# A change to a kernel

A Trainium2 kernel in Tile for eight cores. Each change is traced through the code before it is run; then its result is given, and at the end why.

## The inputs

From the reference program:

~~~python
kernel_name = 'mk_seq_preln_d1_jaxref_r4_77cb8c'
_drawn_inputs = setup_float32
def setup_float32(seed: int=0):
    np.random.seed(seed)
    _w = jnp.asarray
    def _L0_attn_setup():
        import jax, jax.numpy as jnp
        import numpy as np
        BLOCK = 64
        EPS = 1e-06
        def _silu(x):
            return x * jax.nn.sigmoid(x)
        key = jax.random.key(0)
        k1, k2, k3, k4 = jax.random.split(key, 4)
        embed_dim, hidden_dim = (512, 512)
        b, n, h = (2, 1024, 16)
        x = jax.random.normal(k1, (b, n, embed_dim), dtype=jnp.float32)
        slope_rate = jax.random.uniform(k2, (h, 1, 1), dtype=jnp.float32, minval=0.01, maxval=1.0)
        W_qkvu = jax.random.normal(k3, (4 * hidden_dim, embed_dim), dtype=jnp.float32) / np.sqrt(embed_dim)
        W_out = jax.random.normal(k4, (embed_dim, hidden_dim), dtype=jnp.float32) / np.sqrt(hidden_dim)
        return {'x': x, 'slope_rate': slope_rate, 'W_qkvu': W_qkvu, 'W_out': W_out}
    _L0_attn_in = _L0_attn_setup()
    def _L0_ffn_setup():
        import jax, jax.numpy as jnp
        import numpy as np
        HIDDEN = 512
        INTER = 1408
        B, S = (2, 512)
        def _ternary(key, shape):
            return jax.random.randint(key, shape, -1, 2).astype(jnp.float32)
        key = jax.random.key(0)
        ks = jax.random.split(key, 7)
        x = jax.random.normal(ks[0], (B, S, HIDDEN), dtype=jnp.float32)
        gate_w = _ternary(ks[1], (INTER, HIDDEN))
        up_w = _ternary(ks[2], (INTER, HIDDEN))
        down_w = _ternary(ks[3], (HIDDEN, INTER))
        gate_s = jax.random.uniform(ks[4], (INTER,), minval=0.01, maxval=0.1, dtype=jnp.float32)
        up_s = jax.random.uniform(ks[5], (INTER,), minval=0.01, maxval=0.1, dtype=jnp.float32)
        down_s = jax.random.uniform(ks[6], (HIDDEN,), minval=0.01, maxval=0.1, dtype=jnp.float32)
        return {'x': x, 'gate_w': gate_w, 'up_w': up_w, 'down_w': down_w, 'gate_s': gate_s, 'up_s': up_s, 'down_s': down_s}
    _L0_ffn_in = _L0_ffn_setup()
    _d = {'L0_attn_x': _L0_attn_in['x'], 'L0_attn_slope_rate': _L0_attn_in['slope_rate'], 'L0_attn_W_qkvu': _L0_attn_in['W_qkvu'], 'L0_attn_W_out': _L0_attn_in['W_out'], 'L0_ffn_gate_w': _L0_ffn_in['gate_w'], 'L0_ffn_up_w': _L0_ffn_in['up_w'], 'L0_ffn_down_w': _L0_ffn_in['down_w'], 'L0_ffn_gate_s': _L0_ffn_in['gate_s'], 'L0_ffn_up_s': _L0_ffn_in['up_s'], 'L0_ffn_down_s': _L0_ffn_in['down_s']}
    _x0 = _d['L0_attn_x']
    _d['L0_attn_x'] = jax.random.normal(jax.random.fold_in(jax.random.key(0), 1), (4, 1024, 512), dtype=_x0.dtype)
    del _x0
    return _d
def setup_float32(seed=0):
    import zlib
    import numpy as np
    out = dict(_drawn_inputs(seed))
    spreads = {}
    factors = {}
    for name, (base, spread) in spreads.items():
        noise = np.random.default_rng([zlib.crc32(name.encode()), seed]).standard_normal(out[name].shape)
        drawn = base * np.exp(spread * noise) if base else spread * noise
        out[name] = jnp.asarray(drawn.astype(out[name].dtype))
    for name, factor in factors.items():
        out[name] = (out[name] * factor).astype(out[name].dtype)
    return out
def setup_inputs():
    return {k: jnp.asarray(v).astype(jnp.bfloat16) for k, v in setup_float32(0).items()}
~~~

## The kernel

This version passes the check below.

~~~python
from contextlib import ExitStack
from concourse import bass, mybir
from concourse.libnrt import PhysicalAddress, logical_to_physical_core_id
from concourse.replica_groups import get_dma_mask_from_physical
BF = mybir.dt.bfloat16
F32 = mybir.dt.float32
ALU = mybir.AluOpType
ACT = mybir.ActivationFunctionType
POOL = mybir.EngineType.Pool
SP = mybir.EngineType.SP
ALL8 = ("core_a", "core_b", "hbm")
ARMS = 256
ENGINES = {mybir.EngineType.PE, mybir.EngineType.Activation, mybir.EngineType.DVE, POOL, SP}
def input_shard_spec():
    return {
        "L0_attn_x": (("core_a", "core_b"), "hbm", None),
        "L0_attn_W_out": (ALL8, None),
        "L0_ffn_gate_w": (None, ("core_b", "hbm")),
        "L0_ffn_up_w": (None, ("core_b", "hbm")),
        "L0_ffn_down_w": (ALL8, None),
        "L0_ffn_down_s": (ALL8,),
    }
def peer_of(arm, rank):
    logical = arm.logical - arm.logical % 8 + rank
    phys = logical_to_physical_core_id(logical, arm.node_id_4)
    return PhysicalAddress.from_phys(phys, arm.node_id_4)
def kernel(tc, ins, outs):
    nc = tc.nc
    out = outs[0]
    x_in = ins["L0_attn_x"]
    slope = ins["L0_attn_slope_rate"]
    wqkvu = ins["L0_attn_W_qkvu"]
    wout = ins["L0_attn_W_out"]
    gw, uw, dw = ins["L0_ffn_gate_w"], ins["L0_ffn_up_w"], ins["L0_ffn_down_w"]
    gs, us, ds_ = ins["L0_ffn_gate_s"], ins["L0_ffn_up_s"], ins["L0_ffn_down_s"]
    with ExitStack() as es:
        cp = es.enter_context(tc.sbuf_pool(name="const", bufs=1))
        wp = es.enter_context(tc.sbuf_pool(name="work", bufs=4))
        pp = es.enter_context(tc.psum_pool(name="pp", bufs=3))
        sp = es.enter_context(tc.psum_pool(name="sp", bufs=4))
        ap = es.enter_context(tc.psum_pool(name="ap", bufs=1))
        def ct(shape, dt, name, tag=None):
            return cp.tile(shape, dt, name=name, tag=tag or name)
        def ps(dt=F32, pool=pp):
            nm = {id(pp): "ps", id(sp): "sc", id(ap): "pa"}[id(pool)]
            return pool.tile([128, 512 if dt == F32 else 1024], dt, name=nm, tag=nm)
        ev1 = ct([128, 8, 512], BF, "ev1")
        ev2 = ct([128, 8, 1664], BF, "ev2")
        ev3 = ct([128, 8, 704], BF, "ev3")
        mine1 = ct([128, 512], BF, "mine1")
        mine2 = ct([128, 1664], BF, "mine2")
        mine3 = ct([128, 704], BF, "mine3")
        sin = ct([128, 128], BF, "sin")
        pieces = [(0, 0, 512), (1, 0, 512), (2, 0, 512), (3, 0, 256), (3, 256, 256)]
        gath = [ct([128, 8, n], BF, f"gath{i}") for i, (_, _, n) in enumerate(pieces)]
        nc.gpsimd.memset(sin[:], 0.0)
        cc = es.enter_context(
            tc.collective(
                replica_groups=[list(range(8))],
                shared_outs=[ev1[:], ev2[:], ev3[:], sin[:]] + [g[:] for g in gath],
                sems=4 + len(pieces),
            )
        )
        s_w1, s_w2, s_w3, s_st, *s_g = cc.sems
        es.enter_context(tc.manual_schedule(engines=ENGINES))
        groups = "R p f -> S p R f"
        slb = ct([128, 16], BF, "slb")
        nc.scalar.dma_start(
            slb[:], slope[:, :, :].rearrange("h a b -> (h a b)").partition_broadcast(128)
        )
        xs = ct([128, 4, 512], BF, "xs")
        xv = x_in[0].rearrange("(t p) f -> p t f", p=128)
        wk_n = ct([128, 4, 512], BF, "wk_n")
        wq_n = ct([128, 4, 512], BF, "wq_n")
        qview = wqkvu[0:512, :].rearrange("(m p) f -> p m f", p=128)
        kview = wqkvu[512:1024, :].rearrange("(m p) f -> p m f", p=128)
        for t0, t1 in ((0, 1), (1, 2), (2, 4)):
            nc.sync.dma_start(xs[:, t0:t1, :], xv[:, t0:t1, :])
        for h in range(2):
            nc.scalar.dma_start(wk_n[:, 2 * h : 2 * h + 2, :], kview[:, 2 * h : 2 * h + 2, :])
        vu = ct([128, 512], BF, "vu")
        gu_n = ct([128, 11, 128], BF, "gu_n")
        for arm in tc.SwitchCoreId([SP], n=ARMS):
            r = arm.logical % 8
            nc.sync.dma_start(vu[:], wqkvu[1024 + r * 128 : 1152 + r * 128, :])
            nc.sync.dma_start(gu_n[:], (gw if r < 4 else uw)[:, :].rearrange("(j p) f -> p j f", p=128))
        for h in range(2):
            nc.scalar.dma_start(wq_n[:, 2 * h : 2 * h + 2, :], qview[:, 2 * h : 2 * h + 2, :])
        wo_n = ct([64, 512], BF, "wo_n")
        dw_n = ct([64, 1408], BF, "dw_n")
        gus = ct([22, 128], BF, "gus")
        dsc = ct([64, 1], BF, "dsc")
        nc.sync.dma_start(wo_n[:], wout[:, :])
        nc.sync.dma_start(gus[0:11, :], gs[:].rearrange("(j p) -> j p", p=128))
        nc.sync.dma_start(gus[11:22, :], us[:].rearrange("(j p) -> j p", p=128))
        nc.sync.dma_start(dsc[:], ds_[:].unsqueeze(1))
        nc.sync.dma_start(dw_n[:], dw[:, :])
        ident = ct([128, 128], BF, "ident")
        nc.gpsimd.memset(ident[:], 0.0)
        nc.gpsimd.affine_select(
            out=ident[:], in_=ident[:], compare_op=ALU.not_equal, fill=1.0,
            base=0, pattern=[[-1, 128]], channel_multiplier=1,
        )
        nhalf = ct([128, 1], F32, "nhalf")
        nc.vector.memset(nhalf[:], -0.5)
        ones = ct([128, 1], BF, "ones")
        nc.vector.memset(ones[:], 1.0)
        warm = ct([128, 1], F32, "warm")
        nc.scalar.activation(warm[:], nhalf[:], ACT.Exp)
        idx = ct([128, 128], F32, "idx")
        nc.gpsimd.iota(idx[:], pattern=[[1, 128]], base=0, channel_multiplier=-1,
                       allow_small_or_imprecise_dtypes=True)
        mp1 = ct([128, 128], F32, "mp1")
        nc.gpsimd.iota(mp1[:], pattern=[[1, 128]], base=1, channel_multiplier=0,
                       allow_small_or_imprecise_dtypes=True)
        rem = ct([128, 1], F32, "rem")
        nc.gpsimd.iota(rem[:], pattern=[[1, 1]], base=-127, channel_multiplier=1,
                       allow_small_or_imprecise_dtypes=True)
        coff = ct([128, 4], F32, "coff")
        nc.gpsimd.iota(coff[:], pattern=[[128, 4]], base=0, channel_multiplier=0,
                       allow_small_or_imprecise_dtypes=True)
        arg = ct([128, 2592], F32, "arg")
        dec = ct([128, 2592], BF, "dec")
        nsl = ct([128, 16], F32, "nsl")
        nsp = ct([128, 4], F32, "nsp")
        nc.vector.tensor_scalar_max(idx[:], idx[:], 0.0)
        nc.vector.tensor_scalar_mul(nsl[:], slb[:], -1.0)
        nslv = nsl[:].rearrange("p (g j) -> p j g", j=4)
        def mask_arg(eng, h0, h1):
            eng.tensor_tensor(
                arg[:, h0 * 128 : h1 * 128].rearrange("p (h m) -> p h m", m=128),
                idx[:].unsqueeze(1).to_broadcast([128, h1 - h0, 128]),
                nsl[:, h0:h1].unsqueeze(2).to_broadcast([128, h1 - h0, 128]), ALU.mult)
        mask_arg(nc.vector, 0, 8)
        mask_arg(nc.gpsimd, 8, 16)
        for j in range(4):
            nc.vector.tensor_copy(nsp[32 * j : 32 * j + 32, :], nslv[32 * j : 32 * j + 32, j, :])
        nc.vector.tensor_tensor(
            arg[:, 2048:2560].rearrange("p (g m) -> p g m", g=4),
            mp1[:].unsqueeze(1).to_broadcast([128, 4, 128]),
            nsp[:].unsqueeze(2).to_broadcast([128, 4, 128]), ALU.mult)
        nc.vector.tensor_tensor(
            arg[:, 2560:2576].rearrange("p (c g) -> p c g", c=4),
            coff[:].unsqueeze(2).to_broadcast([128, 4, 4]),
            nsp[:].unsqueeze(1).to_broadcast([128, 4, 4]), ALU.mult)
        nc.vector.tensor_scalar(arg[:, 2576:2592], nsl[:], rem[:], -1.0, ALU.mult, ALU.mult)
        lamf = ct([128, 32], F32, "lamf")
        lam = lamf[:, 0:16].rearrange("p (c g) -> p c g", c=4)
        kdec = lamf[:, 16:32]
        mask = dec[:, 0:2048].rearrange("p (h m) -> p h m", m=128)
        qdec = dec[:, 2048:2560].rearrange("p (g m) -> p g m", g=4)
        nc.scalar.activation(dec[:, 0:1024], arg[:, 0:1024], ACT.Exp)
        nc.scalar.activation(dec[:, 2048:2560], arg[:, 2048:2560], ACT.Exp)
        nc.scalar.activation(lamf[:], arg[:, 2560:2592], ACT.Exp)
        def mask_tri(h0, h1):
            nc.gpsimd.affine_select(
                out=mask[:, h0:h1, :], in_=mask[:, h0:h1, :], compare_op=ALU.is_ge, fill=0.0,
                base=0, pattern=[[0, h1 - h0], [1, 128]], channel_multiplier=-1,
            )
        def transpose4(src, dst, eng, pool=None):
            p = ps(BF, pool or pp)
            for k in range(4):
                nc.tensor.transpose(
                    p[:, k * 128 : k * 128 + 128], src[:, k * 128 : k * 128 + 128], ident[:]
                )
            pv = p[:, 0:512].rearrange("p (k f) -> p k f", k=4)
            if eng == "v":
                nc.vector.tensor_copy(dst, pv)
            else:
                nc.scalar.copy(dst, pv)
        def rsqrt_eps(dst, src, eps):
            nc.gpsimd.tensor_scalar_add(dst, src, eps)
            nc.gpsimd.tensor_tensor(dst, dst, nhalf[:], ALU.pow)
        def ln_stats(src):
            st = wp.tile([128, 6], F32, name="st", tag="st")
            mv = wp.tile([128, 2], F32, name="mv", tag="mv")
            rs = wp.tile([128, 1], F32, name="rs", tag="rs")
            nc.vector.bn_stats(st[:], src)
            nc.vector.bn_aggr(mv[:], st[:])
            nc.vector.tensor_scalar_add(mv[:, 1:2], mv[:, 1:2], 1e-5)
            nc.gpsimd.tensor_tensor(rs[:], mv[:, 1:2], nhalf[:], ALU.pow)
            return mv, rs
        def ln_apply(src, mv, rs):
            xn = wp.tile([128, 512], BF, name="xn", tag="xn")
            nc.vector.tensor_scalar(xn[:], src, mv[:, 0:1], rs[:], ALU.subtract, ALU.mult)
            return xn
        xT = ct([128, 4, 512], BF, "xT")
        wkT = ct([128, 4, 512], BF, "wkT")
        wqT = ct([128, 4, 512], BF, "wqT")
        msl = [slice(m * 128, m * 128 + 128) for m in range(4)]
        st1 = [ln_stats(xs[:, t, :]) for t in range(2)]
        for m in range(2):
            transpose4(wk_n[:, m, :], wkT[:, :, msl[m]], "s", sp)
        nc.scalar.activation(dec[:, 1024:2048], arg[:, 1024:2048], ACT.Exp)
        warm2 = ct([128, 1], F32, "warm2")
        nc.scalar.activation(warm2[:], nhalf[:], ACT.Silu)
        for m in range(2, 4):
            transpose4(wk_n[:, m, :], wkT[:, :, msl[m]], "s", sp)
        xn = [ln_apply(xs[:, t, :], *st1[t]) for t in range(2)]
        for t in range(2):
            transpose4(xn[t], xT[:, :, msl[t]], "v")
        st1 = [ln_stats(xs[:, t, :]) for t in range(2, 4)]
        m1 = mine1[:].rearrange("p (k f) -> p k f", k=4)
        transpose4(vu, m1, "s")
        inc1 = cc.remote_dma_broadcast_einops(ev1[:], mine1[:], remote_sem=s_w1, repeat=groups)
        cc.wait_inc(s_w1, inc1, acquire=[ev1[:]])
        mask_tri(0, 8)
        mask_tri(8, 16)
        xn = [ln_apply(xs[:, t, :], *st1[t - 2]) for t in range(2, 4)]
        for t in range(2, 4):
            transpose4(xn[t - 2], xT[:, :, msl[t]], "v")
        for m in range(4):
            transpose4(wq_n[:, m, :], wqT[:, :, msl[m]], "sv"[m % 2], sp)
        kT = ct([128, 4, 512], BF, "kT")
        qT = ct([128, 4, 512], BF, "qT")
        qd = ct([128, 4, 512], BF, "qd")
        uT = ct([128, 4, 512], BF, "uT", "wq_n")
        vN = ct([128, 4, 512], BF, "vN")
        kd = ct([128, 4, 512], BF, "kd")
        for g in range(4):
            p = ps()
            for k in range(4):
                nc.tensor.matmul(p[:], lhsT=wkT[:, k, msl[g]], rhs=xT[:, k, :],
                                 start=k == 0, stop=k == 3)
            nc.scalar.activation(kT[:, g, :], p[:], ACT.Silu)
        gusT = ct([128, 22], F32, "gusT")
        dsf = ct([64, 1], F32, "dsf")
        def share2():
            p = ps()
            for k in range(4):
                nc.tensor.matmul(p[:, k * 64 : k * 64 + 64], lhsT=wo_n[:, msl[k]],
                                 rhs=ident[0:64, 0:64], start=True, stop=True)
            nc.scalar.copy(mine2[:, 1408:1664], p[:, 0:256])
            for j0, j1 in ((0, 6), (6, 11)):
                p = ps(BF)
                for j in range(j0, j1):
                    nc.tensor.transpose(p[:, (j - j0) * 128 : (j - j0) * 128 + 128],
                                        gu_n[:, j, :], ident[:])
                nc.vector.tensor_copy(mine2[:, j0 * 128 : j1 * 128], p[:, 0 : (j1 - j0) * 128])
            inc2 = cc.remote_dma_broadcast_einops(ev2[:], mine2[:], remote_sem=s_w2, repeat=groups)
            cc.wait_inc(s_w2, inc2, acquire=[ev2[:]])
        def share3():
            p = ps(BF)
            nc.tensor.transpose(p[:, 0:22], gus[:], ident[0:22, 0:22])
            nc.vector.tensor_copy(gusT[:], p[:, 0:22])
            nc.vector.tensor_copy(dsf[:], dsc[:])
            dd = ct([64, 64], BF, "dd")
            nc.vector.tensor_scalar_mul(dd[:], ident[0:64, 0:64], dsf[:, 0:1])
            for j0, j1 in ((0, 8), (8, 11)):
                p = ps()
                for j in range(j0, j1):
                    nc.tensor.matmul(p[:, (j - j0) * 64 : (j - j0) * 64 + 64],
                                     lhsT=dw_n[:, j * 128 : j * 128 + 128],
                                     rhs=dd[:], start=True, stop=True)
                nc.scalar.copy(mine3[:, j0 * 64 : j1 * 64], p[:, 0 : (j1 - j0) * 64])
        def send3():
            inc3 = cc.remote_dma_broadcast_einops(ev3[:], mine3[:], remote_sem=s_w3, repeat=groups)
            cc.wait_inc(s_w3, inc3, acquire=[ev3[:]])
        P = [None] * 16
        def q_scores(g):
            p = ps()
            for k in range(4):
                nc.tensor.matmul(p[:], lhsT=wqT[:, k, msl[g]], rhs=xT[:, k, :],
                                 start=k == 0, stop=k == 3)
            nc.scalar.activation(qT[:, g, :], p[:], ACT.Silu)
            nc.gpsimd.tensor_tensor(
                qd[:, g, :].rearrange("p (c m) -> p c m", c=4),
                qT[:, g, :].rearrange("p (c m) -> p c m", c=4),
                qdec[:, g, :].unsqueeze(1).to_broadcast([128, 4, 128]), ALU.mult)
        def scores(g):
            banks = [ps(pool=sp) for _ in range(4)]
            for c in range(4):
                for j in range(4):
                    sl_ = slice(32 * j, 32 * j + 32)
                    nc.tensor.matmul(banks[j][:, msl[c]], lhsT=kT[sl_, g, msl[c]],
                                     rhs=qT[sl_, g, msl[c]], start=True, stop=True)
            for j in range(4):
                pt = cp.tile([128, 4, 128], BF, name="P", tag=f"P{4 * g + j}")
                src = banks[j][:].rearrange("p (c m) -> p c m", c=4)
                if j % 2:
                    raw = wp.tile([128, 4, 128], BF, name="raw", tag="raw", bufs=2)
                    nc.scalar.copy(raw[:], src)
                    src = raw[:]
                nc.vector.tensor_tensor(
                    pt[:], src, mask[:, 4 * g + j, :].unsqueeze(1).to_broadcast([128, 4, 128]),
                    ALU.mult)
                P[4 * g + j] = pt
        q_scores(0)
        share2()
        scores(0)
        q_scores(1)
        scores(1)
        for t in range(4):
            p = ps()
            for k in range(4):
                nc.tensor.matmul(p[:], lhsT=xT[:, k, msl[t]], rhs=ev1[:, 0:4, msl[k]],
                                 start=k == 0, stop=k == 3)
            nc.scalar.copy(vN[:, t, :], p[:])
        for t in range(4):
            p = ps(BF)
            for g in range(4):
                nc.tensor.transpose(p[:, msl[g]], kT[:, g, msl[t]], ident[:])
            nc.vector.tensor_tensor(
                kd[:, t, :].rearrange("p (h d) -> p h d", h=16),
                p[:, 0:512].rearrange("p (h d) -> p h d", h=16),
                kdec.unsqueeze(2).to_broadcast([128, 16, 32]), ALU.mult)
        pa = ps(pool=ap)
        L = ct([128, 4, 128], F32, "L")
        fs = ct([128, 128], BF, "fs")
        tmp = ct([128, 128], F32, "tmp")
        nc.gpsimd.memset(L[:, 0, :], 0.0)
        def b3(a):
            return a.rearrange("p (g e) -> p g e", g=4)
        def states(c):
            for g in range(4):
                for j in range(4):
                    h = 4 * g + j
                    nc.tensor.matmul(
                        pa[32 * j : 32 * j + 32, c * 128 + g * 32 : c * 128 + g * 32 + 32],
                        lhsT=kd[:, c, h * 32 : h * 32 + 32], rhs=vN[:, c, h * 32 : h * 32 + 32],
                        start=True, stop=True)
        for c in range(4):
            states(c)
        nc.vector.tensor_copy(L[:, 1, :], pa[:, msl[0]])
        lam1 = lam[:, 1, :].unsqueeze(2).to_broadcast([128, 4, 32])
        for c in range(1, 4):
            nc.vector.tensor_tensor(b3(tmp[:]), b3(L[:, c, :]), lam1, ALU.mult)
            dst = L[:, c + 1, :] if c < 3 else fs[:]
            nc.vector.tensor_tensor(dst, tmp[:], pa[:, msl[c]], ALU.add)
        for arm in tc.SwitchCoreId([POOL], n=ARMS):
            r = arm.logical % 8
            if r % 2 == 0:
                to = peer_of(arm, r + 1)
                cc.remote_dma(sin[:], fs[:], remote_sem=s_st, pid=to.pnc, routing_id=to.rid,
                              dma_engine_mask=get_dma_mask_from_physical(arm.pa.phys, to.phys))
            else:
                cc.wait_inc(s_st, 16, acquire=[sin[:]])
        for g in (2, 3):
            q_scores(g)
            scores(g)
        share3()
        send3()
        for g in range(4):
            p = ps()
            for k in range(4):
                nc.tensor.matmul(p[:], lhsT=ev1[:, 4 + g, msl[k]], rhs=xT[:, k, :],
                                 start=k == 0, stop=k == 3)
            nc.scalar.copy(uT[:, g, :], p[:])
        S = ct([128, 4, 128], F32, "S")
        Sb = ct([128, 4, 128], BF, "Sb")
        nc.vector.tensor_tensor(
            S[:].rearrange("p c (g e) -> p c g e", g=4),
            b3(sin[:]).unsqueeze(1).to_broadcast([128, 4, 4, 32]),
            lam.unsqueeze(3).to_broadcast([128, 4, 4, 32]), ALU.mult)
        nc.vector.tensor_tensor(Sb[:], S[:], L[:], ALU.add)
        uo = ct([128, 4, 512], BF, "uo", "wkT")
        osq = ct([128, 4, 512], BF, "osq", "kd")
        x1 = ct([128, 4, 512], F32, "x1")
        x2T = ct([128, 4, 512], BF, "x2T", "wqT")
        po = [ps(pool=sp) for _ in range(4)]
        def av(c):
            for g in range(4):
                for j in range(4):
                    h = 4 * g + j
                    nc.tensor.matmul(po[c][32 * j : 32 * j + 32, msl[g]],
                                     lhsT=vN[:, c, h * 32 : h * 32 + 32], rhs=P[h][:, c, :],
                                     start=g == 0, stop=False)
        def inter(c):
            for g in range(4):
                for j in range(4):
                    sl_ = slice(32 * j, 32 * j + 32)
                    nc.tensor.matmul(po[c][sl_, msl[g]],
                                     lhsT=Sb[sl_, c, g * 32 : g * 32 + 32], rhs=qd[sl_, g, msl[c]],
                                     start=False, stop=g == 3,
                                     tile_position=(32 * j, 32 * j))
            pv = po[c][:].rearrange("p (g m) -> p g m", g=4)
            nc.scalar.activation(osq[:, :, msl[c]], pv, ACT.Square)
            nc.vector.tensor_tensor(uo[:, :, msl[c]], pv, uT[:, :, msl[c]], ALU.mult)
        rmss = [None] * 4
        def rms(t):
            pr = ps(pool=ap)
            for g in range(4):
                nc.tensor.matmul(pr[:, 0:1], lhsT=osq[:, g, msl[t]], rhs=ones[:],
                                 start=g == 0, stop=g == 3)
            r = wp.tile([128, 1], F32, name="rms", tag="rms")
            nc.vector.tensor_scalar(r[:], pr[:, 0:1], 1.0 / 512, 1e-6, ALU.mult, ALU.add)
            nc.gpsimd.tensor_tensor(r[:], r[:], nhalf[:], ALU.pow)
            rmss[t] = r
        lnd = [None] * 4
        def outproj(t):
            p = ps()
            for g in range(4):
                nc.tensor.matmul(p[:], lhsT=uo[:, g, msl[t]],
                                 rhs=ev2[:, :, 1408 + g * 64 : 1408 + g * 64 + 64],
                                 start=g == 0, stop=g == 3)
            nc.vector.scalar_tensor_tensor(x1[:, t, :], p[:], rmss[t][:], xs[:, t, :],
                                           ALU.mult, ALU.add)
            mv, rs = ln_stats(x1[:, t, :])
            lnd[t] = (mv, rs)
        def ln2(t):
            lnd[t] = ln_apply(x1[:, t, :], *lnd[t])
        def trans2(t):
            transpose4(lnd[t], x2T[:, :, msl[t]], "s")
        for c in range(4):
            av(c)
        inter(0)
        inter(1)
        rms(0)
        rms(1)
        outproj(0)
        outproj(1)
        inter(2)
        ln2(0)
        inter(3)
        ln2(1)
        trans2(0)
        trans2(1)
        hd = ct([128, 11, 512], BF, "hd")
        def gate_up(half, j):
            hs = slice(half * 256, half * 256 + 256)
            p = ps(pool=sp)
            for w in range(2):
                for k in range(4):
                    nc.tensor.matmul(p[:, w * 256 : w * 256 + 256],
                                     lhsT=ev2[:, 4 * w + k, j * 128 : j * 128 + 128],
                                     rhs=x2T[:, k, hs], start=k == 0, stop=k == 3)
            sg = wp.tile([128, 256], BF, name="sg", tag="sg")
            nc.scalar.activation(sg[:], p[:, 0:256], ACT.Silu, scale=gusT[:, j : j + 1])
            nc.vector.scalar_tensor_tensor(hd[:, j, hs], p[:, 256:512], gusT[:, 11 + j : 12 + j],
                                           sg[:], ALU.mult, ALU.mult)
        ov = out[:, :, :].rearrange("b (h t p) f -> p t (b h) f", h=2, t=4)
        def down(i):
            t, c0, n = pieces[i]
            p = ps()
            for j in range(11):
                nc.tensor.matmul(p[:, 0:n], lhsT=hd[:, j, msl[t]],
                                 rhs=ev3[:, c0 // 64 : (c0 + n) // 64, j * 64 : j * 64 + 64],
                                 start=j == 0, stop=j == 10)
            y = wp.tile([128, n], BF, name="y", tag=f"y{i}", bufs=1)
            nc.vector.tensor_tensor(y[:], p[:, 0:n], x1[:, t, c0 : c0 + n], ALU.add)
            for arm in tc.SwitchCoreId([POOL, SP], n=ARMS):
                r = arm.logical % 8
                to = peer_of(arm, 0)
                if r != 0:
                    cc.remote_dma(gath[i][:, r, :], y[:], remote_sem=s_g[i], pid=to.pnc,
                                  routing_id=to.rid,
                                  dma_engine_mask=get_dma_mask_from_physical(arm.pa.phys, to.phys))
                else:
                    n_in = 0
                    for q in range(1, 8):
                        n_in += bin(get_dma_mask_from_physical(
                            peer_of(arm, q).phys, arm.pa.phys)).count("1")
                    cc.wait_inc(s_g[i], n_in, acquire=[gath[i][:]])
                    nc.sync.dma_start(ov[:, t, 0, c0 : c0 + n], y[:])
                    nc.sync.dma_start(ov[:, t, 1:8, c0 : c0 + n], gath[i][:, 1:8, :])
        for j in range(11):
            gate_up(0, j)
            if j == 1:
                rms(2)
                outproj(2)
            elif j == 2:
                rms(3)
                outproj(3)
                ln2(2)
            elif j == 4:
                ln2(3)
            elif j == 6:
                trans2(2)
            elif j == 8:
                trans2(3)
        down(0)
        down(1)
        for j in range(11):
            gate_up(1, j)
        down(2)
        down(3)
        down(4)
~~~

## The check

Each version is built for the chip and then run in the instruction-level simulator with its race detector on. The run must end, and the outputs must be finite and agree with the reference within bounds. A version can fail by a data race, a semaphore race, a deadlock, NaN or inf, wrong values, a read of memory that it has not written, or a refusal by the build. The simulator fills memory that was never written with NaN and refuses most reads of bytes that still belong to an earlier tile. Tile gives a tile its slot at its first write; tiles of one tag take their slots in the order in which the code first writes them, while other ready work may be reordered; a deadlock over slots is found when the kernel is built. The race detector takes semaphore waits and drains, with what follows from them, as order. Queue order serves between TensorE's matmuls and transposes, except in the row-tile case below; on another engine it does not order a compute instruction's write after an earlier compute instruction's read, whatever the distance. It also counts as data races, when nothing orders them, two engines on one PSUM bank and 32-partition quadrant, reads included; two matmuls from different row tiles of one tiling mode into one bank and quadrant; and two Pool instructions in which different Q7 cores both read or both write the same 16 partitions, the cores being counted from each operand's start partition. A wait on an engine's compute instruction covers its earlier compute instructions. Most reads of SBUF or PSUM bytes last written under another tensor's name are refused, padding included.

## Change 1, to the kernel above

~~~diff
--- before.py
+++ after.py
@@ -64,6 +64,12 @@
         s_w1, s_w2, s_w3, s_st, *s_g = cc.sems
         es.enter_context(tc.manual_schedule(engines=ENGINES))
         groups = "R p f -> S p R f"
+        nhalf = ct([128, 1], F32, "nhalf")
+        nc.vector.memset(nhalf[:], -0.5)
+        ones = ct([128, 1], BF, "ones")
+        nc.vector.memset(ones[:], 1.0)
+        warm = ct([128, 1], F32, "warm")
+        nc.scalar.activation(warm[:], nhalf[:], ACT.Exp)
         slb = ct([128, 16], BF, "slb")
         nc.scalar.dma_start(
             slb[:], slope[:, :, :].rearrange("h a b -> (h a b)").partition_broadcast(128)
@@ -80,105 +86,101 @@
             nc.scalar.dma_start(wk_n[:, 2 * h : 2 * h + 2, :], kview[:, 2 * h : 2 * h + 2, :])
         vu = ct([128, 512], BF, "vu")
         gu_n = ct([128, 11, 128], BF, "gu_n")
-        for arm in tc.SwitchCoreId([SP], n=ARMS):
-            r = arm.logical % 8
-            nc.sync.dma_start(vu[:], wqkvu[1024 + r * 128 : 1152 + r * 128, :])
-            nc.sync.dma_start(gu_n[:], (gw if r < 4 else uw)[:, :].rearrange("(j p) f -> p j f", p=128))
-        for h in range(2):
-            nc.scalar.dma_start(wq_n[:, 2 * h : 2 * h + 2, :], qview[:, 2 * h : 2 * h + 2, :])
         wo_n = ct([64, 512], BF, "wo_n")
         dw_n = ct([64, 1408], BF, "dw_n")
         gus = ct([22, 128], BF, "gus")
         dsc = ct([64, 1], BF, "dsc")
+        for arm in tc.SwitchCoreId([SP], n=ARMS):
+            r = arm.logical % 8
+            nc.sync.dma_start(vu[:], wqkvu[1024 + r * 128 : 1152 + r * 128, :])
+            nc.sync.dma_start(wq_n[:], qview)
+            nc.sync.dma_start(gu_n[:], (gw if r < 4 else uw)[:, :].rearrange("(j p) f -> p j f", p=128))
         nc.sync.dma_start(wo_n[:], wout[:, :])
+        nc.sync.dma_start(dsc[:], ds_[:].unsqueeze(1))
+        nc.sync.dma_start(dw_n[:], dw[:, :])
         nc.sync.dma_start(gus[0:11, :], gs[:].rearrange("(j p) -> j p", p=128))
         nc.sync.dma_start(gus[11:22, :], us[:].rearrange("(j p) -> j p", p=128))
-        nc.sync.dma_start(dsc[:], ds_[:].unsqueeze(1))
-        nc.sync.dma_start(dw_n[:], dw[:, :])
         ident = ct([128, 128], BF, "ident")
         nc.gpsimd.memset(ident[:], 0.0)
         nc.gpsimd.affine_select(
             out=ident[:], in_=ident[:], compare_op=ALU.not_equal, fill=1.0,
             base=0, pattern=[[-1, 128]], channel_multiplier=1,
         )
-        nhalf = ct([128, 1], F32, "nhalf")
-        nc.vector.memset(nhalf[:], -0.5)
-        ones = ct([128, 1], BF, "ones")
-        nc.vector.memset(ones[:], 1.0)
-        warm = ct([128, 1], F32, "warm")
-        nc.scalar.activation(warm[:], nhalf[:], ACT.Exp)
         idx = ct([128, 128], F32, "idx")
         nc.gpsimd.iota(idx[:], pattern=[[1, 128]], base=0, channel_multiplier=-1,
                        allow_small_or_imprecise_dtypes=True)
+        nc.gpsimd.tensor_scalar_max(idx[:], idx[:], 0.0)
         mp1 = ct([128, 128], F32, "mp1")
         nc.gpsimd.iota(mp1[:], pattern=[[1, 128]], base=1, channel_multiplier=0,
                        allow_small_or_imprecise_dtypes=True)
         rem = ct([128, 1], F32, "rem")
-        nc.gpsimd.iota(rem[:], pattern=[[1, 1]], base=-127, channel_multiplier=1,
+        nc.gpsimd.iota(rem[:], pattern=[[1, 1]], base=127, channel_multiplier=-1,
                        allow_small_or_imprecise_dtypes=True)
         coff = ct([128, 4], F32, "coff")
         nc.gpsimd.iota(coff[:], pattern=[[128, 4]], base=0, channel_multiplier=0,
                        allow_small_or_imprecise_dtypes=True)
-        arg = ct([128, 2592], F32, "arg")
-        dec = ct([128, 2592], BF, "dec")
+        arg = ct([128, 1552], F32, "arg")
+        dec = ct([128, 16, 128], BF, "dec")
+        qdec = ct([128, 4, 128], BF, "qdec")
         nsl = ct([128, 16], F32, "nsl")
         nsp = ct([128, 4], F32, "nsp")
-        nc.vector.tensor_scalar_max(idx[:], idx[:], 0.0)
+        lamf = ct([128, 16], F32, "lamf")
+        lam = lamf[:].rearrange("p (c g) -> p c g", c=4)
+        kdec = ct([128, 16], F32, "kdec")
+        mask = dec[:]
         nc.vector.tensor_scalar_mul(nsl[:], slb[:], -1.0)
         nslv = nsl[:].rearrange("p (g j) -> p j g", j=4)
-        def mask_arg(eng, h0, h1):
-            eng.tensor_tensor(
-                arg[:, h0 * 128 : h1 * 128].rearrange("p (h m) -> p h m", m=128),
+        for h in range(8):
+            nc.scalar.activation(mask[:, h, :], idx[:], ACT.Exp, scale=nsl[:, h : h + 1])
+        def mask_arg(h0, h1):
+            nc.gpsimd.tensor_tensor(
+                arg[:, (h0 - 8) * 128 : (h1 - 8) * 128].rearrange("p (h m) -> p h m", m=128),
                 idx[:].unsqueeze(1).to_broadcast([128, h1 - h0, 128]),
                 nsl[:, h0:h1].unsqueeze(2).to_broadcast([128, h1 - h0, 128]), ALU.mult)
-        mask_arg(nc.vector, 0, 8)
-        mask_arg(nc.gpsimd, 8, 16)
-        for j in range(4):
-            nc.vector.tensor_copy(nsp[32 * j : 32 * j + 32, :], nslv[32 * j : 32 * j + 32, j, :])
-        nc.vector.tensor_tensor(
-            arg[:, 2048:2560].rearrange("p (g m) -> p g m", g=4),
-            mp1[:].unsqueeze(1).to_broadcast([128, 4, 128]),
-            nsp[:].unsqueeze(2).to_broadcast([128, 4, 128]), ALU.mult)
-        nc.vector.tensor_tensor(
-            arg[:, 2560:2576].rearrange("p (c g) -> p c g", c=4),
-            coff[:].unsqueeze(2).to_broadcast([128, 4, 4]),
-            nsp[:].unsqueeze(1).to_broadcast([128, 4, 4]), ALU.mult)
-        nc.vector.tensor_scalar(arg[:, 2576:2592], nsl[:], rem[:], -1.0, ALU.mult, ALU.mult)
-        lamf = ct([128, 32], F32, "lamf")
-        lam = lamf[:, 0:16].rearrange("p (c g) -> p c g", c=4)
-        kdec = lamf[:, 16:32]
-        mask = dec[:, 0:2048].rearrange("p (h m) -> p h m", m=128)
-        qdec = dec[:, 2048:2560].rearrange("p (g m) -> p g m", g=4)
-        nc.scalar.activation(dec[:, 0:1024], arg[:, 0:1024], ACT.Exp)
-        nc.scalar.activation(dec[:, 2048:2560], arg[:, 2048:2560], ACT.Exp)
-        nc.scalar.activation(lamf[:], arg[:, 2560:2592], ACT.Exp)
+        def mask_exp(h0, h1):
+            nc.scalar.activation(mask[:, h0:h1, :],
+                                 arg[:, (h0 - 8) * 128 : (h1 - 8) * 128].rearrange("p (h m) -> p h m", m=128),
+                                 ACT.Exp)
         def mask_tri(h0, h1):
             nc.gpsimd.affine_select(
                 out=mask[:, h0:h1, :], in_=mask[:, h0:h1, :], compare_op=ALU.is_ge, fill=0.0,
                 base=0, pattern=[[0, h1 - h0], [1, 128]], channel_multiplier=-1,
             )
+        def decay_args():
+            for j in range(4):
+                nc.gpsimd.tensor_copy(nsp[32 * j : 32 * j + 32, :], nslv[32 * j : 32 * j + 32, j, :])
+            nc.gpsimd.tensor_tensor(
+                arg[:, 1024:1536].rearrange("p (g m) -> p g m", g=4),
+                mp1[:].unsqueeze(1).to_broadcast([128, 4, 128]),
+                nsp[:].unsqueeze(2).to_broadcast([128, 4, 128]), ALU.mult)
+            nc.gpsimd.tensor_tensor(
+                arg[:, 1536:1552].rearrange("p (c g) -> p c g", c=4),
+                coff[:].unsqueeze(2).to_broadcast([128, 4, 4]),
+                nsp[:].unsqueeze(1).to_broadcast([128, 4, 4]), ALU.mult)
+        def decay_exps():
+            nc.scalar.activation(qdec[:].rearrange("p g m -> p (g m)"), arg[:, 1024:1536], ACT.Exp)
+            nc.scalar.activation(lamf[:], arg[:, 1536:1552], ACT.Exp)
+            nc.scalar.activation(kdec[:], nsl[:], ACT.Exp, scale=rem[:])
+        def evac(eng, dst, src):
+            if eng == "v":
+                nc.vector.tensor_copy(dst, src)
+            else:
+                nc.scalar.copy(dst, src)
         def transpose4(src, dst, eng, pool=None):
             p = ps(BF, pool or pp)
             for k in range(4):
                 nc.tensor.transpose(
                     p[:, k * 128 : k * 128 + 128], src[:, k * 128 : k * 128 + 128], ident[:]
                 )
-            pv = p[:, 0:512].rearrange("p (k f) -> p k f", k=4)
-            if eng == "v":
-                nc.vector.tensor_copy(dst, pv)
-            else:
-                nc.scalar.copy(dst, pv)
-        def rsqrt_eps(dst, src, eps):
-            nc.gpsimd.tensor_scalar_add(dst, src, eps)
-            nc.gpsimd.tensor_tensor(dst, dst, nhalf[:], ALU.pow)
+            evac(eng, dst, p[:, 0:512].rearrange("p (k f) -> p k f", k=4))
         def ln_stats(src):
             st = wp.tile([128, 6], F32, name="st", tag="st")
             mv = wp.tile([128, 2], F32, name="mv", tag="mv")
             rs = wp.tile([128, 1], F32, name="rs", tag="rs")
             nc.vector.bn_stats(st[:], src)
             nc.vector.bn_aggr(mv[:], st[:])
-            nc.vector.tensor_scalar_add(mv[:, 1:2], mv[:, 1:2], 1e-5)
-            nc.gpsimd.tensor_tensor(rs[:], mv[:, 1:2], nhalf[:], ALU.pow)
+            nc.gpsimd.tensor_scalar_add(rs[:], mv[:, 1:2], 1e-5)
+            nc.gpsimd.tensor_tensor(rs[:], rs[:], nhalf[:], ALU.pow)
             return mv, rs
         def ln_apply(src, mv, rs):
             xn = wp.tile([128, 512], BF, name="xn", tag="xn")
@@ -188,43 +190,61 @@
         wkT = ct([128, 4, 512], BF, "wkT")
         wqT = ct([128, 4, 512], BF, "wqT")
         msl = [slice(m * 128, m * 128 + 128) for m in range(4)]
-        st1 = [ln_stats(xs[:, t, :]) for t in range(2)]
+        mask_arg(8, 12)
+        s1 = [None] * 4
+        s1[0] = ln_stats(xs[:, 0, :])
+        s1[1] = ln_stats(xs[:, 1, :])
+        xn0 = ln_apply(xs[:, 0, :], *s1[0])
+        transpose4(wk_n[:, 0, :], wkT[:, :, msl[0]], "s", sp)
+        transpose4(wk_n[:, 1, :], wkT[:, :, msl[1]], "s", sp)
+        mask_exp(8, 12)
+        transpose4(xn0, xT[:, :, msl[0]], "s")
+        s1[2] = ln_stats(xs[:, 2, :])
+        xn1 = ln_apply(xs[:, 1, :], *s1[1])
+        transpose4(wk_n[:, 2, :], wkT[:, :, msl[2]], "s", sp)
+        transpose4(wk_n[:, 3, :], wkT[:, :, msl[3]], "s", sp)
+        s1[3] = ln_stats(xs[:, 3, :])
+        transpose4(xn1, xT[:, :, msl[1]], "v")
+        m1 = mine1[:].rearrange("p (k f) -> p k f", k=4)
+        transpose4(vu, m1, "s")
+        mask_arg(12, 16)
+        decay_args()
+        inc1 = cc.remote_dma_broadcast_einops(ev1[:], mine1[:], remote_sem=s_w1, repeat=groups)
+        cc.wait_inc(s_w1, inc1, acquire=[ev1[:]])
+        xn2 = ln_apply(xs[:, 2, :], *s1[2])
+        transpose4(xn2, xT[:, :, msl[2]], "v")
+        xn3 = ln_apply(xs[:, 3, :], *s1[3])
         for m in range(2):
-            transpose4(wk_n[:, m, :], wkT[:, :, msl[m]], "s", sp)
-        nc.scalar.activation(dec[:, 1024:2048], arg[:, 1024:2048], ACT.Exp)
+            transpose4(wq_n[:, m, :], wqT[:, :, msl[m]], "v", sp)
+        transpose4(xn3, xT[:, :, msl[3]], "v")
+        mask_exp(12, 16)
+        decay_exps()
         warm2 = ct([128, 1], F32, "warm2")
         nc.scalar.activation(warm2[:], nhalf[:], ACT.Silu)
         for m in range(2, 4):
-            transpose4(wk_n[:, m, :], wkT[:, :, msl[m]], "s", sp)
-        xn = [ln_apply(xs[:, t, :], *st1[t]) for t in range(2)]
-        for t in range(2):
-            transpose4(xn[t], xT[:, :, msl[t]], "v")
-        st1 = [ln_stats(xs[:, t, :]) for t in range(2, 4)]
-        m1 = mine1[:].rearrange("p (k f) -> p k f", k=4)
-        transpose4(vu, m1, "s")
-        inc1 = cc.remote_dma_broadcast_einops(ev1[:], mine1[:], remote_sem=s_w1, repeat=groups)
-        cc.wait_inc(s_w1, inc1, acquire=[ev1[:]])
-        mask_tri(0, 8)
-        mask_tri(8, 16)
-        xn = [ln_apply(xs[:, t, :], *st1[t - 2]) for t in range(2, 4)]
-        for t in range(2, 4):
-            transpose4(xn[t - 2], xT[:, :, msl[t]], "v")
-        for m in range(4):
-            transpose4(wq_n[:, m, :], wqT[:, :, msl[m]], "sv"[m % 2], sp)
+            transpose4(wq_n[:, m, :], wqT[:, :, msl[m]], "v", sp)
+        for h in range(0, 16, 4):
+            mask_tri(h, h + 4)
         kT = ct([128, 4, 512], BF, "kT")
         qT = ct([128, 4, 512], BF, "qT")
         qd = ct([128, 4, 512], BF, "qd")
         uT = ct([128, 4, 512], BF, "uT", "wq_n")
         vN = ct([128, 4, 512], BF, "vN")
         kd = ct([128, 4, 512], BF, "kd")
-        for g in range(4):
+        def proj(w, dst, g):
             p = ps()
             for k in range(4):
-                nc.tensor.matmul(p[:], lhsT=wkT[:, k, msl[g]], rhs=xT[:, k, :],
+                nc.tensor.matmul(p[:], lhsT=w[:, k, msl[g]], rhs=xT[:, k, :],
                                  start=k == 0, stop=k == 3)
-            nc.scalar.activation(kT[:, g, :], p[:], ACT.Silu)
+            nc.scalar.activation(dst[:, g, :], p[:], ACT.Silu)
+        def qdecay(g):
+            nc.gpsimd.tensor_tensor(
+                qd[:, g, :].rearrange("p (c m) -> p c m", c=4),
+                qT[:, g, :].rearrange("p (c m) -> p c m", c=4),
+                qdec[:, g, :].unsqueeze(1).to_broadcast([128, 4, 128]), ALU.mult)
         gusT = ct([128, 22], F32, "gusT")
         dsf = ct([64, 1], F32, "dsf")
+        dd = ct([64, 64], BF, "dd")
         def share2():
             p = ps()
             for k in range(4):
@@ -236,16 +256,13 @@
                 for j in range(j0, j1):
                     nc.tensor.transpose(p[:, (j - j0) * 128 : (j - j0) * 128 + 128],
                                         gu_n[:, j, :], ident[:])
-                nc.vector.tensor_copy(mine2[:, j0 * 128 : j1 * 128], p[:, 0 : (j1 - j0) * 128])
+                nc.scalar.copy(mine2[:, j0 * 128 : j1 * 128], p[:, 0 : (j1 - j0) * 128])
             inc2 = cc.remote_dma_broadcast_einops(ev2[:], mine2[:], remote_sem=s_w2, repeat=groups)
             cc.wait_inc(s_w2, inc2, acquire=[ev2[:]])
         def share3():
             p = ps(BF)
             nc.tensor.transpose(p[:, 0:22], gus[:], ident[0:22, 0:22])
-            nc.vector.tensor_copy(gusT[:], p[:, 0:22])
-            nc.vector.tensor_copy(dsf[:], dsc[:])
-            dd = ct([64, 64], BF, "dd")
-            nc.vector.tensor_scalar_mul(dd[:], ident[0:64, 0:64], dsf[:, 0:1])
+            nc.scalar.copy(gusT[:], p[:, 0:22])
             for j0, j1 in ((0, 8), (8, 11)):
                 p = ps()
                 for j in range(j0, j1):
@@ -257,16 +274,6 @@
             inc3 = cc.remote_dma_broadcast_einops(ev3[:], mine3[:], remote_sem=s_w3, repeat=groups)
             cc.wait_inc(s_w3, inc3, acquire=[ev3[:]])
         P = [None] * 16
-        def q_scores(g):
-            p = ps()
-            for k in range(4):
-                nc.tensor.matmul(p[:], lhsT=wqT[:, k, msl[g]], rhs=xT[:, k, :],
-                                 start=k == 0, stop=k == 3)
-            nc.scalar.activation(qT[:, g, :], p[:], ACT.Silu)
-            nc.gpsimd.tensor_tensor(
-                qd[:, g, :].rearrange("p (c m) -> p c m", c=4),
-                qT[:, g, :].rearrange("p (c m) -> p c m", c=4),
-                qdec[:, g, :].unsqueeze(1).to_broadcast([128, 4, 128]), ALU.mult)
         def scores(g):
             banks = [ps(pool=sp) for _ in range(4)]
             for c in range(4):
@@ -285,25 +292,44 @@
                     pt[:], src, mask[:, 4 * g + j, :].unsqueeze(1).to_broadcast([128, 4, 128]),
                     ALU.mult)
                 P[4 * g + j] = pt
-        q_scores(0)
-        share2()
-        scores(0)
-        q_scores(1)
-        scores(1)
-        for t in range(4):
+        def vproj(t):
             p = ps()
             for k in range(4):
                 nc.tensor.matmul(p[:], lhsT=xT[:, k, msl[t]], rhs=ev1[:, 0:4, msl[k]],
                                  start=k == 0, stop=k == 3)
             nc.scalar.copy(vN[:, t, :], p[:])
-        for t in range(4):
+        def kdecay(t):
             p = ps(BF)
             for g in range(4):
                 nc.tensor.transpose(p[:, msl[g]], kT[:, g, msl[t]], ident[:])
             nc.vector.tensor_tensor(
                 kd[:, t, :].rearrange("p (h d) -> p h d", h=16),
                 p[:, 0:512].rearrange("p (h d) -> p h d", h=16),
-                kdec.unsqueeze(2).to_broadcast([128, 16, 32]), ALU.mult)
+                kdec[:].unsqueeze(2).to_broadcast([128, 16, 32]), ALU.mult)
+        proj(wkT, kT, 0)
+        proj(wqT, qT, 0)
+        proj(wkT, kT, 1)
+        scores(0)
+        qdecay(0)
+        proj(wqT, qT, 1)
+        share2()
+        proj(wkT, kT, 2)
+        scores(1)
+        qdecay(1)
+        nc.gpsimd.tensor_copy(dsf[:], dsc[:])
+        nc.gpsimd.tensor_scalar_mul(dd[:], ident[0:64, 0:64], dsf[:, 0:1])
+        proj(wqT, qT, 2)
+        proj(wkT, kT, 3)
+        vproj(0)
+        scores(2)
+        qdecay(2)
+        kdecay(0)
+        vproj(1)
+        kdecay(1)
+        vproj(2)
+        kdecay(2)
+        vproj(3)
+        kdecay(3)
         pa = ps(pool=ap)
         L = ct([128, 4, 128], F32, "L")
         fs = ct([128, 128], BF, "fs")
@@ -319,6 +345,8 @@
                         pa[32 * j : 32 * j + 32, c * 128 + g * 32 : c * 128 + g * 32 + 32],
                         lhsT=kd[:, c, h * 32 : h * 32 + 32], rhs=vN[:, c, h * 32 : h * 32 + 32],
                         start=True, stop=True)
+        proj(wqT, qT, 3)
+        qdecay(3)
         for c in range(4):
             states(c)
         nc.vector.tensor_copy(L[:, 1, :], pa[:, msl[0]])
@@ -335,17 +363,18 @@
                               dma_engine_mask=get_dma_mask_from_physical(arm.pa.phys, to.phys))
             else:
                 cc.wait_inc(s_st, 16, acquire=[sin[:]])
-        for g in (2, 3):
-            q_scores(g)
-            scores(g)
+        scores(3)
+        def uproj(half, g):
+            hs = slice(half * 256, half * 256 + 256)
+            p = ps()
+            for k in range(4):
+                nc.tensor.matmul(p[:, 0:256], lhsT=ev1[:, 4 + g, msl[k]], rhs=xT[:, k, hs],
+                                 start=k == 0, stop=k == 3)
+            nc.scalar.mul(uT[:, g, hs], p[:, 0:256], 512.0 ** 0.5)
+        for g in range(4):
+            uproj(0, g)
         share3()
         send3()
-        for g in range(4):
-            p = ps()
-            for k in range(4):
-                nc.tensor.matmul(p[:], lhsT=ev1[:, 4 + g, msl[k]], rhs=xT[:, k, :],
-                                 start=k == 0, stop=k == 3)
-            nc.scalar.copy(uT[:, g, :], p[:])
         S = ct([128, 4, 128], F32, "S")
         Sb = ct([128, 4, 128], BF, "Sb")
         nc.vector.tensor_tensor(
@@ -375,6 +404,8 @@
                                      tile_position=(32 * j, 32 * j))
             pv = po[c][:].rearrange("p (g m) -> p g m", g=4)
             nc.scalar.activation(osq[:, :, msl[c]], pv, ACT.Square)
+        def gated(c):
+            pv = po[c][:].rearrange("p (g m) -> p g m", g=4)
             nc.vector.tensor_tensor(uo[:, :, msl[c]], pv, uT[:, :, msl[c]], ALU.mult)
         rmss = [None] * 4
         def rms(t):
@@ -383,7 +414,7 @@
                 nc.tensor.matmul(pr[:, 0:1], lhsT=osq[:, g, msl[t]], rhs=ones[:],
                                  start=g == 0, stop=g == 3)
             r = wp.tile([128, 1], F32, name="rms", tag="rms")
-            nc.vector.tensor_scalar(r[:], pr[:, 0:1], 1.0 / 512, 1e-6, ALU.mult, ALU.add)
+            nc.vector.tensor_scalar_add(r[:], pr[:, 0:1], 512e-6)
             nc.gpsimd.tensor_tensor(r[:], r[:], nhalf[:], ALU.pow)
             rmss[t] = r
         lnd = [None] * 4
@@ -393,40 +424,54 @@
                 nc.tensor.matmul(p[:], lhsT=uo[:, g, msl[t]],
                                  rhs=ev2[:, :, 1408 + g * 64 : 1408 + g * 64 + 64],
                                  start=g == 0, stop=g == 3)
+            return p
+        def resid(t, p):
             nc.vector.scalar_tensor_tensor(x1[:, t, :], p[:], rmss[t][:], xs[:, t, :],
                                            ALU.mult, ALU.add)
-            mv, rs = ln_stats(x1[:, t, :])
-            lnd[t] = (mv, rs)
+        def stats2(t):
+            lnd[t] = ln_stats(x1[:, t, :])
         def ln2(t):
             lnd[t] = ln_apply(x1[:, t, :], *lnd[t])
         def trans2(t):
             transpose4(lnd[t], x2T[:, :, msl[t]], "s")
-        for c in range(4):
-            av(c)
+        av(0)
+        av(1)
         inter(0)
         inter(1)
+        gated(0)
+        gated(1)
         rms(0)
         rms(1)
-        outproj(0)
-        outproj(1)
+        p0 = outproj(0)
+        p1 = outproj(1)
+        resid(0, p0)
+        stats2(0)
+        for g in range(4):
+            uproj(1, g)
+        av(2)
+        av(3)
+        resid(1, p1)
+        ln2(0)
+        stats2(1)
         inter(2)
-        ln2(0)
         inter(3)
+        gated(2)
         ln2(1)
         trans2(0)
         trans2(1)
+        gated(3)
         hd = ct([128, 11, 512], BF, "hd")
-        def gate_up(half, j):
-            hs = slice(half * 256, half * 256 + 256)
+        def gate_up(t0, n, j):
+            hs = slice(t0 * 128, t0 * 128 + n)
             p = ps(pool=sp)
             for w in range(2):
                 for k in range(4):
-                    nc.tensor.matmul(p[:, w * 256 : w * 256 + 256],
+                    nc.tensor.matmul(p[:, w * n : w * n + n],
                                      lhsT=ev2[:, 4 * w + k, j * 128 : j * 128 + 128],
                                      rhs=x2T[:, k, hs], start=k == 0, stop=k == 3)
-            sg = wp.tile([128, 256], BF, name="sg", tag="sg")
-            nc.scalar.activation(sg[:], p[:, 0:256], ACT.Silu, scale=gusT[:, j : j + 1])
-            nc.vector.scalar_tensor_tensor(hd[:, j, hs], p[:, 256:512], gusT[:, 11 + j : 12 + j],
+            sg = wp.tile([128, n], BF, name="sg", tag=f"sg{n}")
+            nc.scalar.activation(sg[:], p[:, 0:n], ACT.Silu, scale=gusT[:, j : j + 1])
+            nc.vector.scalar_tensor_tensor(hd[:, j, hs], p[:, n : 2 * n], gusT[:, 11 + j : 12 + j],
                                            sg[:], ALU.mult, ALU.mult)
         ov = out[:, :, :].rearrange("b (h t p) f -> p t (b h) f", h=2, t=4)
         def down(i):
@@ -453,25 +498,32 @@
                     cc.wait_inc(s_g[i], n_in, acquire=[gath[i][:]])
                     nc.sync.dma_start(ov[:, t, 0, c0 : c0 + n], y[:])
                     nc.sync.dma_start(ov[:, t, 1:8, c0 : c0 + n], gath[i][:, 1:8, :])
+        pend = {}
         for j in range(11):
-            gate_up(0, j)
-            if j == 1:
+            gate_up(0, 256, j)
+            if j == 0:
                 rms(2)
-                outproj(2)
+                pend[2] = outproj(2)
+            elif j == 1:
+                resid(2, pend[2])
+                stats2(2)
+                rms(3)
+                pend[3] = outproj(3)
             elif j == 2:
-                rms(3)
-                outproj(3)
+                resid(3, pend[3])
                 ln2(2)
+                stats2(3)
             elif j == 4:
                 ln2(3)
+                trans2(2)
             elif j == 6:
-                trans2(2)
-            elif j == 8:
                 trans2(3)
         down(0)
         down(1)
         for j in range(11):
-            gate_up(1, j)
+            gate_up(2, 128, j)
         down(2)
+        for j in range(11):
+            gate_up(3, 128, j)
         down(3)
         down(4)
~~~

### Trace

1. Hunks in order.
   - `nhalf`, `ones` and `warm` move ahead of the loads.
   - `wq_n` becomes one SP load.
   - The small SP loads are reordered.
   - `idx` clipping moves to Pool, and `rem` becomes 127-p.
   - `arg` shrinks to 1552 columns; `dec`, `qdec`, `lamf` and `kdec` become separate tiles.
   - Masks 0-7 become per-head ACT exps with `scale=nsl`.
   - `decay_args` moves the `nsp` copies and two products from DVE to Pool.
   - `ln_stats` puts epsilon on Pool.
   - LN, the transposes, projections, scores, `vproj` and `kdecay` are interleaved anew.
   - `uproj` runs in halves, scaled by sqrt(512); `rms` drops 1/512.
   - `inter` loses `gated`; `outproj` splits from `resid` and `stats2`.
   - `gate_up` takes a width, with tags `sg256` and `sg128`; the second half becomes two passes of 128.

2. Decay values. Does the new `kdec` agree? Before: nsl*(p-127)*(-1) = nsl*(127-p). Now: `ACT.Exp, scale=rem[:]` with rem = 127-p on `nsl`, the same exponent. Mask head 0 is exp(-slope*max(m-p,0)), then `mask_tri` zeroes the other triangle. Head 8 uses arg 0:128, head 15 uses 896:1024, the q decay 1024:1536 and lambda 1536:1552, which ends exactly at the tile's width.

3. Norm. The new r is (sum + 512e-6)^-0.5 = (mean + 1e-6)^-0.5 / sqrt(512). `uT` carries sqrt(512), and `osq` is taken from `po` before gating, so the product in `resid` is unchanged. In `ln_stats`, `rs` is written by the Pool add before the pow reads it. The fp32 scalar operands (`rem`, `nsl`, `dsf`) are legal [P,1] operands.

4. Bytes and first writes. `wq_n` is loaded whole before its transposes. Its tag goes to `uT`, first written in `uproj(0,0)`, after all four transposes. `uo` (tag `wkT`) is first written in `gated(0)`, after `proj(wkT, kT, 3)`. `osq` (tag `kd`) follows `states`, and `x2T` (tag `wqT`) follows `proj(wqT, qT, 3)`. `uproj(0, g)` fills columns 0:256 before `gated(0)`, and `uproj(1, g)` fills 256:512 before `gated(2)`. The `kd` transposes read all four `kT` groups after `proj(wkT, kT, 3)`. `dd` is written by Pool before `share3`. Each read has its writer.

5. Space. `arg`, `dec` and `lamf` took 10368+5184+128 bytes. The replacements take 6208+4096+1024+64+64, about 4 KiB less, and `sg128` adds 1 KiB. SBUF use falls.

6. PSUM slots: can `p0`, `p1` and the second `uproj` set block each other? `pp` has 3 banks. `p0` and `p1` hold two and `uproj(1,0)` takes the third. `resid(0, p0)` is already issued, so a bank comes free for the next, and each `uproj` bank is evacuated by ACT. `resid(1, p1)` needs only `rms(1)`, `p1` and `xs`, none of which waits on those matmuls. `pend[2]` is consumed at j=1 before `pend[3]` is allocated. In `sp`, the four `po` banks are first written 0,1,2,3 and `gate_up` follows; in `ap`, `pa` is read out before the first `pr`. No cycle appears.

7. `inter` leaves `Square` on ACT and the product on DVE reading one `po` bank. They are two engines on one bank, and Tile's bank tracking serializes them. `av` starts each quadrant at g=0 and later columns find their bits clear; moving `av(2)` does not touch that, since each c has its own bank.

8. Cross-core waits. Pool issues the first broadcast after `decay_args`, which needs only early DVE and Pool work; `mine1` comes from ACT, ahead of `mask_exp(12, 16)`. `share2` and `share3` keep send before wait. `qdecay(3)` stands before the state exchange. Even cores send `fs`, and odd cores wait for 16. Counts and semaphores are unchanged.

9. `for j in range(4): nc.gpsimd.tensor_copy(nsp[32 * j : 32 * j + 32, :], ...)`. These were DVE copies. On Pool, cores count from the operand's start partition. At j=0, cores 0 and 1 serve partitions 0-15 and 16-31. At j=1, core 0 reads `nsl` and writes `nsp` on partitions 32-47, and core 1 serves 48-63. At j=3, core 0 serves 96-111. Directly before, `mask_arg(12, 16)` on Pool covers 128 partitions from 0, so core 2 reads `nsl` and `idx` and writes `arg` on 32-47.

10. Is there a wait between `mask_arg(12, 16)` and the j=1 copy? The copy's input `nsl` comes from DVE, written once, and Pool already waited for it at `mask_arg(8, 12)`. `nsp` is fresh and `mask_arg` never touches it. `mask_arg` writes arg 512:1024, which the copy does not read. No data dependency links them, so a dependency-derived wait has no cause. The Trainium skill's GPSIMD page states that consecutive Pool instructions are no barrier between Q7 cores: a core starts the next when its own share is done. Core 0 can therefore be at the j=1 copy while core 2 is still in `mask_arg`. Both read `nsl` on partitions 32-47, which is the pair the check counts as a race.

11. The other side: the product after the copies reads `nsp`, a true read-after-write, so a wait closes that end. The copies against each other touch disjoint partitions. The `dsf` and `dd` operations start at partition 0, where core numbers agree with the full-width ones. Only the front of the copy group stays open. Whether Tile adds an ordering for cores that differ is not visible in the printed lines.

12. Weighing: values, slots, space and semaphores close. The open place is the Pool copies with start partitions 32, 64 and 96 behind `mask_arg(12, 16)`, where different Q7 cores read and write the same 16-partition groups with no data dependency to produce a wait. It depends on no input values. The forecast is a data race there, with the reservation that Tile may order such pairs by itself.

Verdict before the run: it fails with a data race (chance of passing: 36 in 100).

### Result

The version passed the check.

## Why change 1 passed

A near version was refused by the build:

~~~text
ValueError: I-1816 (InstTensorScalarPtr): ins[0], tensor 'pa_1810', is in PSUM, which the Pool engine (nc.gpsimd) cannot read or write, and the compiler refuses it. Issue this instruction on nc.vector or nc.scalar, or give it a tensor in SBUF
~~~

From that version to this one:

~~~diff
--- before.py
+++ after.py
@@ -415,5 +415,5 @@
                                  start=g == 0, stop=g == 3)
             r = wp.tile([128, 1], F32, name="rms", tag="rms")
-            nc.gpsimd.tensor_scalar_add(r[:], pr[:, 0:1], 512e-6)
+            nc.vector.tensor_scalar_add(r[:], pr[:, 0:1], 512e-6)
             nc.gpsimd.tensor_tensor(r[:], r[:], nhalf[:], ALU.pow)
             rmss[t] = r
~~~

The near version's message names `pa_1810`, a PSUM tile, as an operand of a Pool instruction. In `rms`, `pr = ps(pool=ap)` is PSUM under the name `pa`, and TensorE writes its sum there. The change replaced the two-operation `tensor_scalar` by an add of `512e-6`; the near version put that add on `nc.gpsimd`, and this one keeps `nc.vector.tensor_scalar_add(r[:], pr[:, 0:1], 512e-6)`. The rule is in the message and in the PSUM page of the Trainium skill: GpSimd has no route to PSUM, while VectorE reads it. The `pow` that stays on Pool takes only `r` and `nhalf`, both in SBUF.

The other work that the change moves to Pool keeps to SBUF: the `nsp` copies, the two decay products, the clip of `idx`, `dsf`, `dd`, and the epsilon add on `mv`. The new readers of PSUM, such as `evac`, `uproj` and `gated`, use ACT or DVE.

The arithmetic agrees as well: `uT` carries `512.0 ** 0.5`, which cancels the factor 1/sqrt(512) that `r` gains when `rms` drops the 1/512.

The copies at partitions 32, 64 and 96 share `nsl` with `mask_arg(12, 16)` on other cores. The pass reported no race there; the printed lines do not show what, if anything, ordered them, and the pass settles nothing about the chip.

The trace in hindsight. Step 10 went too far at "Core 0 can therefore be at the j=1 copy"; that no data dependency links the two instructions is true. It took the absence of a data dependency for the absence of any order, although step 11 admitted that an ordering by Tile was not visible, and step 12 still ranked the race first. The printed code shows the overlap but not whether a wait is added, so the ground held a doubt rather than a finding; the run reported no race.

The place no step visited is the engine and memory of each moved operand. Step 3 checked the norm's algebra and called scalar operands legal, but never asked where `pr[:, 0:1]` lives. `pr = ps(pool=ap)` beside `nc.vector.tensor_scalar_add` shows it before any run.

Step 6 says `pend[2]` is consumed "before `pend[3]` is allocated"; at j=1 `resid(2, pend[2])` does precede `outproj(3)`, so that holds. Step 5's bytes also recount: 15680 against 11456, less 1 KiB for the net growth of `sg128`'s four slots. Step 8 places a send and a wait in `share3`, which only fills `gusT` and `mine3`; both are in `send3`.

To carry over. When a change moves small operations from VectorE to GpSimd, check for each tensor operand whether its pool is SBUF or PSUM, following helpers such as `ps` to the pool.
